# A change to a kernel

A Trainium2 kernel in Tile. Each change is traced through the code before it is run; then its result is given, and at the end why.

## The inputs

The reference program's inputs, by name, type and shape:

~~~text
x: float32 [32, 512, 32, 32]
L0_conv_w1: float32 [1024, 512]
L0_conv_w2: float32 [512, 1024]
L1_conv_kernels: float32 [512, 16, 3, 3]
L2_conv_in_w: float32 [512, 512]
L2_conv_in_b: float32 [512]
L2_conv_c1_w: float32 [256, 256]
L2_conv_c1_b: float32 [256]
L2_conv_c2_w: float32 [256, 256, 2, 2]
L2_conv_c2_b: float32 [256]
L2_conv_c3_w: float32 [256, 256, 2, 2]
L2_conv_c3_b: float32 [256]
L2_conv_out_w: float32 [512, 256]
L2_conv_out_b: float32 [512]
L2_conv_xw1: float32 [40, 256]
L2_conv_dtw1: float32 [256, 8]
L2_conv_dtb1: float32 [256]
L2_conv_Al1: float32 [256, 16]
L2_conv_Dv1: float32 [256]
L2_conv_g1: float32 [256]
L2_conv_be1: float32 [256]
L2_conv_xw2: float32 [40, 256]
L2_conv_dtw2: float32 [256, 8]
L2_conv_dtb2: float32 [256]
L2_conv_Al2: float32 [256, 16]
L2_conv_Dv2: float32 [256]
L2_conv_g2: float32 [256]
L2_conv_be2: float32 [256]
L2_conv_xw3: float32 [40, 256]
L2_conv_dtw3: float32 [256, 8]
L2_conv_dtb3: float32 [256]
L2_conv_Al3: float32 [256, 16]
L2_conv_Dv3: float32 [256]
L2_conv_g3: float32 [256]
L2_conv_be3: float32 [256]
L3_conv_w_offset: float32 [3, 1, 3]
L3_conv_w_deform: float32 [3]
L3_conv_b_deform: float32 []
~~~

## The kernel

This version passes the check below. Parts that the changes do not touch are left out, as marked.

~~~python
from contextlib import ExitStack
import concourse.bass as bass
import concourse.tile as tile
from concourse import mybir
from concourse._compat import with_exitstack
from concourse.masks import make_identity
F32 = mybir.dt.float32
BF16 = mybir.dt.bfloat16
AF = mybir.ActivationFunctionType
ALU = mybir.AluOpType
P = 128
CT = 4
HW = 1024
# ... lines 14 to 21 left out
HB = 512
# ... lines 23 to 27 left out
FRONT = (30.9, 63.6)
INPUTS = (109.0, 112.0)
Z = (86.2, 90.1)
DOWN = 114.3
LOWER = (11.8, 36.0)
FINE1 = (21.1, 47.3)
FINE0 = (55.2, 78.2)
OUTPUT = (112.5, 123.5)
BACK = (65.7, 148.5)
SPECTRA = (51.7, 128.4)
# ... lines 38 to 40 left out
FRONT_E = (45.0, 45.0)
INPUTS_E = 8.0
LOWER_E = (0.0, 24.0)
EVACUATE = 85.0
LN_LATE = 10.1
B_AHEAD, A_AHEAD, L_AHEAD, DB_AHEAD = 5.8, 5.9, 14.7, 1.3
# ... lines 47 to 53 stand in the diff
        self.kept = 0
        self.subs = {}
class Op:
    def __init__(self, seq, key, eng, dur, fn, size):
        self.seq, self.key, self.eng, self.dur, self.fn, self.size = seq, key, eng, dur, fn, size
        self.waits, self.users, self.acq, self.bufs = 0, [], [], []
        self.part = 0
        self.start = self.end = None
class Plan:
# ... lines 63 to 71 left out
    def op(self, eng, dur, fn, r=(), w=(), key=0.0, acq=(), size=0):
# ... lines 73 to 75 left out
        if eng == "PE":
            dur *= PE_RATE
        o = Op(len(self.ops), key, eng, dur, fn, size)
        o.cross = self.cross
        before, touched = {}, {}
# ... lines 81 to 110 left out
    def order(self):
# ... lines 112 to 120 left out
        ready = {e: [] for e in engines}
# ... lines 122 to 141 left out
        while events:
            now = events[0][0]
            touched = set()
            while events and events[0][0] <= now:
# ... lines 146 to 149 left out
                elif kind == 1:
                    touched.add(o)
# ... lines 152 to 164 left out
            while again:
                again = False
                for e in engines:
                    while idle[e] <= now and ready[e]:
                        _, _, o = heapq.heappop(ready[e])
# ... lines 170 to 203 left out
def between(order):
    pe = [o for o in order if o.eng == "PE"]
    ends = {}
    for i, o in enumerate(pe):
        for b in o.bufs:
            if b.kept:
                ends.setdefault((b, o.part), [i, i])[1] = i
    opens = {v[0]: k for k, v in ends.items()}
    spare, line = {}, []
    for i, (o, after) in enumerate(zip(pe[:-1], pe[1:])):
        if i in opens:
            line.append(opens[i])
        line = [b for b in line if ends[b][1] > i]
        gap = after.start - o.start - o.dur
        if line and gap > KEEP_MIN:
            b, part = max(line, key=lambda k: k[0].kept)
            lo = part * b.kept
# ... lines 221 to 235 stand in the diff
def kernel_body(ctx: ExitStack, tc: tile.TileContext, t: dict, out: bass.AP):
    nc = tc.nc
    x = t["x"]
    B = x.shape[0]
    const = ctx.enter_context(tc.tile_pool(name="const", bufs=1))
# ... lines 241 to 245 left out
    shapes = {
# ... lines 247 to 257 left out
        "xd": ([P, HB], F32, 1, False),
        "g2": ([P, 2, HB], F32, 4, False),
        "sx": ([P, 2, HW], F32, 1, False),
# ... lines 261 to 263 left out
        "dg": ([P, P], F32, 1, True),
        "sv": ([P, 16, 2], F32, 2, True),
        "dt": ([P, 2, HW], F32, 4, True),
        "cb": ([P, HW], F32, 2, True),
        "da": ([P, HW], F32, 2, True),
        "yv": ([P, HW], F32, 2, True),
        "yc": ([P, 256], F32, 1, True),
        "ln": ([P, 2, HB], F32, 1, True),
# ... lines 272 to 279 left out
    banks = {"mm": ([P, HB], 2, False), "pb": ([P, HW], 2, True), "y0": ([P, HB], 1, True), "y1b": ([P, HB], 1, True)}
    scratch = {
        "xr": ([P, CT, HW], 5), "xo": ([P, CT, HW], 3), "zs": ([2, P, HW], 4), "fs": ([2, P, HW], 4),
# ... lines 283 to 306 left out
    for w in tiles["sv"]:
# ... lines 308 to 356 left out
    sel_b = const.tile([96, 4, P], BF16, name="sel_b")
    none_b = const.tile([96, P], BF16, name="none_b")
    nc.vector.memset(none_b, 0.0)
    def bcast_load(name, n):
        w = const.tile([P, n], F32, name=f"w_{name}")
        later(w, t[name].to_broadcast([P, n]))
# ... lines 363 to 373 left out
    halves = [slice(h * HB, (h + 1) * HB) for h in range(2)]
    def flat(ap):
        names = " ".join("abcd"[: len(ap.shape) - 1])
        return ap.rearrange(f"p {names} -> p ({names})")
    def mm():
        return pl.buf("mm")
    def pe(fn, dur, r, w, key, acq=()):
        return pl.op("PE", dur, fn, r, w, key, acq)
    def act(fn, n, r, w, key, ptr=False, acq=()):
        return pl.op("ACT", t_act(n, ptr), fn, r, w, key, acq)
    def dve(fn, n, r, w, key, acq=()):
        return pl.op("DVE", t_dve(n), fn, r, w, key, acq)
    def pool(fn, n, r, w, key, acq=()):
        return pl.op("POOL", t_pool(n), fn, r, w, key, acq)
    def dma(fn, size, r, w, key, acq=()):
# ... lines 389 to 391 left out
    def bn(sm, o, src, key, read):
        for h in range(2):
            dve(
                lambda h=h: nc.vector.bn_stats(
                    sm.t[:, o + 6 * h : o + 6 * h + 6], src()[:, halves[h]]
                ),
                HB, read, [(sm, (o, h))], key,
# ... lines 399 to 405 stand in the diff
            lambda: nc.gpsimd.tensor_tensor(dst(), v(), mhalf[:, 0:n], ALU.pow), 240, bufs, bufs, key
        )
    def group_stats(mean, var, gm, rstd, q, w, key, read, write, n=CT):
        ps = mm()
# ... lines 410 to 414 left out
        act(lambda: nc.scalar.copy(gm(), ps.t[:, 0:n]), n, [ps], write, key)
        act(lambda: nc.scalar.activation(q(), q(), AF.Square), n, write, write, key)
        p2 = mm()
        def sums():
            nc.tensor.matmul(p2.t[:, 0:n], lhsT=gavg, rhs=q(), start=True, stop=False)
            nc.tensor.matmul(p2.t[:, 0:n], lhsT=gavg, rhs=var(), start=False, stop=True)
        pe(sums, 0.59, [*read, *write], [p2], key)
        dve(lambda: nc.vector.tensor_scalar_add(w(), p2.t[:, 0:n], 1e-5), n, [p2], write, key)
        root(rstd, w, n, write, key)
    def sigmoid_to(dst, v, e, n, read, write, key, bias=0.0):
        act(
            lambda: nc.scalar.activation(e(), v(), AF.Exp, scale=-1.0, bias=bias), n, read, write, key
        )
        act(lambda: nc.scalar.activation(e(), e(), AF.Copy, bias=1.0), n, write, write, key)
        dve(lambda: nc.vector.reciprocal(dst(), e()), n, write, write, key)
# ... lines 430 to 436 stand in the diff
        cw, ix, sf, w, in2 = pl.buf("cb"), pl.buf("cb"), pl.buf("xd"), pl.buf("wt"), pl.buf(None)
        dma(lambda: nc.sync.dma_start(cw.t[:, 0:512], flat(t["c1_w"])), P * 2048, [], [cw], key)
        dma(lambda: nc.sync.dma_start(ix.t, flat(t["in_wx"])), P * 4096, [], [ix], key)
        def in_all():
# ... lines 441 to 445 left out
        for i in range(0, len(late), 4):
            def go(part=late[i : i + 4]):
                for f in part:
                    f()
            pl.op("SP", 4 * T_DMA, go, [], [(ready, i)], key, size=P * 1024)
        dma(lambda: nc.sync.dma_start(sf.t[0:96], flat(t["sel_b"])), P * 2048, [], [sf], key)
        dve(lambda: nc.vector.tensor_copy(flat(sel_b), sf.t[0:96]), HB, [sf], [(ready, "b")], key)
        for k in range(CT):
            ps = mm()
            def product(ps=ps, k=k):
                for j in range(2):
                    nc.tensor.matmul(
                        ps.t[:, 0:256], lhsT=ix.t[:, j * HB + k * P : j * HB + (k + 1) * P],
# ... lines 459 to 463 left out
        ps = mm()
# ... lines 465 to 471 left out
        late_ = [(ready, i) for i in range(0, len(late), 4)]
        pe(biases, 0.6, [cw, *late_], [ps], key)
        dve(lambda: nc.vector.tensor_add(c_b[0], c_b[0], ps.t[:, 0:2]), 2, [ps, *late_], [(ready, "c")], key)
        for i, al in enumerate(A):
            act(lambda al=al: nc.scalar.activation(al, al, AF.Exp), 32, late_, [(ready, ("A", i))], key)
            act(lambda al=al: nc.scalar.mul(al, al, -1.0), 32, [(ready, ("A", i))], [(ready, ("A", i))], key)
        act(lambda: nc.scalar.mul(nb_def, nb_def, -1.0), 1, late_, [(ready, "d")], key)
        for i in range(3):
            for k in range(3):
                def tap(i=i, k=k):
                    o = band[:, i, 2 - k : 2 - k + P]
                    nc.vector.scalar_tensor_tensor(
                        o, in0=ident, scalar=w_off[:, 3 * i + k : 3 * i + k + 1], in1=o,
                        op0=ALU.mult, op1=ALU.add,
                    )
                dve(tap, P, [*late_, (ready, ("w", i))], [(ready, ("w", i))], key)
        for i in (1, 2):
            terms = (BE[1], BE[1], BE[0], BE[1]) if i == 1 else (BE[2], BE[2])
            pool(
                lambda i=i, z=terms: nc.gpsimd.tensor_add(besum[i], z[0], z[1]), 2, late_,
                [(ready, ("e", i))], key,
            )
            for z in terms[2:]:
                pool(
                    lambda i=i, z=z: nc.gpsimd.tensor_add(besum[i], besum[i], z), 2,
                    [(ready, ("e", i))], [(ready, ("e", i))], key,
                )
        return in2
    def spectra(b, k0, k1):
        for c in range(CT):
            key = k0 + (k1 - k0) * c / CT
            sx, sm = pl.buf("sx" if b else "dt"), pl.buf("sms")
            st = (stats[b][0], (b, c))
# ... lines 505 to 508 left out
            a, z = (sx, 0), [(sx, (1, h)) for h in range(2)]
            dma(
                lambda b=b, c=c, sx=sx: nc.sync.dma_start(sx.t[:, 0, :], xv[b, :, c, :]),
                P * HW * 4, [], [a], key,
            )
            dma(
                lambda b=b, c=c, sx=sx: nc.sync.dma_start(sx.t[:, 1, :], t["xt"][b, c]),
                P * HW * 4, [], z, key,
            )
            bn(sm, 0, lambda sx=sx: sx.t[:, 0, :], key, [a])
            gs = (sm, "g")
            group_stats(
                cols(12), cols(13), s(0), s(1), cols(14), cols(15), key, [(sm, (0, 2))], [gs, st], 1,
            )
            act(
                lambda b=b, c=c, sm=sm: nc.scalar.copy(stat(b)[:, 3:5, c], sm.t[:, 12:14]), 2,
                [(sm, (0, 2))], [st], key,
            )
            dve(
# ... lines 528 to 534 stand in the diff
                    ps = mm()
                    def turn(ps=ps, h=h, sx=sx):
                        for j in range(4):
                            i = (h * 4 + j) * P
                            nc.tensor.transpose(
                                ps.t[:, j * P : (j + 1) * P], sx.t[:, 0, i : i + P], ident
                            )
                    pe(turn, 0.8, [a], [ps], key)
                    act(
                        lambda ps=ps, h=h, sx=sx: nc.scalar.copy(sx.t[:, 1, halves[h]], ps.t), HB,
                        [ps], [z[h]], key,
                    )
                for h in range(2):
                    ps = mm()
                    def dcts(ps=ps, h=h, sx=sx):
                        for j in range(4):
                            i = (h * 4 + j) * P
                            nc.tensor.matmul(
                                ps.t[:, j * P : (j + 1) * P], lhsT=sx.t[:, 1, i : i + P], rhs=dct,
                                start=True, stop=True,
                            )
                    pe(dcts, 1.15, [z[h], st if step else (sm, (0, 2))], [ps], key)
                    if step == 0:
                        def put(ps=ps, h=h, sx=sx):
                            dst = sx.t[:, 0, :].rearrange("p (k r) -> p r k", k=IMG)
                            nc.scalar.copy(
                                dst[:, h * 16 : (h + 1) * 16, :],
                                ps.t.rearrange("p (r k) -> p r k", k=IMG),
                            )
                        act(put, 1000, [ps], [a], key, True)
                    else:
                        act(
                            lambda ps=ps, h=h, sx=sx, sm=sm, s=s: nc.scalar.activation(
# ... lines 568 to 580 stand in the diff
                        lambda sx=sx, sm=sm: nc.scalar.activation(
                            sx.t[:, 0, 0:IMG], sx.t[:, 0, 0:IMG], AF.Identity, bias=sm.t[:, 16:17]
                        ),
                        IMG, [gs, a], [a], key, True,
                    )
            g2 = (sm, "s")
            pool(
                lambda sm=sm: nc.gpsimd.tensor_add(sm.t[:, 24:26], sm.t[:, 20:22], sm.t[:, 22:24]), 2,
                [g2], [g2], key,
            )
            def tiny(o, i, by, f, op0, sm=sm, key=key, g2=g2):
                dve(
# ... lines 593 to 599 stand in the diff
            dve(
                lambda sm=sm: nc.vector.tensor_scalar_add(sm.t[:, 34:35], sm.t[:, 34:35], 1e-6), 1,
                [g2], [g2], key,
            )
            root(cols(35), cols(34), 1, [g2], key)
            tiny(36, 24, 35, -1.0 / HW, ALU.mult)
            act(
                lambda sm=sm, sx=sx: nc.scalar.activation(
# ... lines 608 to 614 stand in the diff
                    stat(b)[:, 2, c : c + 1], sm.t[:, 37:38], 1.0 / HW
                ),
                1, [g2], [st], key,
            )
    def weights(b, first="dt"):
        w = pl.buf("wt" if b else first)
        return w, lambda: w.t if b else w.t.rearrange("p a l -> p (a l)")
    def channel_weights(b0, n, key):
        sm = pl.buf("smw")
        sg = stats[b0][0]
        st = [(sg, (b, c)) for b in range(b0, b0 + n) for c in range(CT)]
        def hid(k):
            return sm.t[:, k * n : (k + 1) * n]
        for h in range(2):
            w, wf = weights(b0, "f1")
            dma(
                lambda wf=wf, h=h: nc.sync.dma_start(
                    wf().rearrange("p (c m) -> p c m", c=CT), t["w1"][:, :, h * HB : (h + 1) * HB]
# ... lines 633 to 636 left out
            for m in range(4):
                def up(wf=wf, ps=ps, m=m):
                    for c in range(CT):
                        nc.tensor.matmul(
                            ps.t[:, m * n : (m + 1) * n],
                            lhsT=wf()[:, c * HB + m * P : c * HB + (m + 1) * P],
                            rhs=sg.t[:, 0:n, 2, c], start=(c == 0), stop=(c == CT - 1),
                        )
                pe(up, 1.28, [w, *st], [ps], key)
# ... lines 646 to 651 left out
        for h in range(2):
            w, wf = weights(b0, ("y1", "sx")[h])
# ... lines 654 to 671 left out
            sigmoid_to(
# ... lines 673 to 675 left out
                [(sm, "e"), *st], key,
# ... lines 677 to 688 left out
    def front(b, S, k0, k1):
        xb = pl.buf("x")
        sm = pl.buf("smf")
        st = [(stats[b][0], (b, c)) for c in range(CT)]
# ... lines 693 to 712 left out
        sk, ps = pl.buf("smk"), mm()
        def blocks(ps=ps):
# ... lines 715 to 722 left out
        act(lambda ps=ps: nc.scalar.copy(sk.t[:, 0:48], ps.t[0:96, 0:48]), 48, [ps], [(sk, 0)], k0)
# ... lines 724 to 736 left out
        xr = S["xr"] = pl.buf("xr")
        sn = pl.buf("smn")
        for c in range(CT):
            key = k0 + (k1 - k0) * (c + 0.3) / (CT + 1)
# ... lines 741 to 750 left out
            act(
                lambda ps=ps, wk=wk: nc.scalar.copy(
# ... lines 753 to 756 left out
            pool(
                lambda wk=wk, c=c: g.tensor_mul(
                    wk.t[0:96], wk.t[0:96], by_block(0)[:, :, c : c + 1].to_broadcast([96, 4, 96])
# ... lines 760 to 764 left out
            pool(
                lambda c=c, centre=centre: g.tensor_mul(
                    centre(),
                    ident[32:64, 32:64].rearrange("p (o m) -> p o m", o=1).to_broadcast([32, 4, 32]),
                    by_block(2)[32:64, :, c : c + 1].to_broadcast([32, 4, 32]),
# ... lines 770 to 778 left out
            for h in range(2):
# ... lines 780 to 788 left out
                for n, dy in enumerate((1, 0, 2)):
# ... lines 790 to 800 left out
                                start=(n == 0), stop=(n == 2),
                            )
                    pe(conv, 1.12, [wk, pk], [ps], key, [xb])
                act(
                    lambda c=c, h=h, ps=ps: nc.scalar.activation(
# ... lines 806 to 819 stand in the diff
        def n_(i):
            return lambda: sn.t[:, 4 * i : 4 * i + 4]
        moments(n_, mean1, f(0), sn, key, [sm], st)
        gm, rstd, o2, q2, w2 = (n_(i) for i in range(4, 9))
        group_stats(f(0), n_(2), gm, rstd, q2, w2, key, [sn, *st], [sn])
        pool(lambda: g.tensor_mul(o2(), gm(), rstd()), 4, [sn], [sn], key)
        act(lambda: nc.scalar.activation(o2(), o2(), AF.Copy, scale=-1.0), 4, [sn], [sn], key)
        for c in range(CT):
            def xc(c=c):
                return xb.t[:, c, :]
            affine(xc, xc, col(rstd, c), col(o2, c), [sn, (xb, c)], [(xb, c)], key)
        S["hn"] = xb
    def dense(w, rhs, m, cols, reads, ps, key, acq=(), opened=False):
# ... lines 833 to 839 left out
    def down_conv(lv, f, side, S, key):
        n = side * side
        w, wf = weights(S["b"])
        dma(lambda: nc.sync.dma_start(wf(), flat(t[f"c{lv}_w"])), P * 8192, [], [w], key)
        fo = pl.buf(f"f{lv}")
        for m in range(2):
            ps = mm()
            for k in range(2):
                for q0 in (0, 2):
                    def part(m=m, k=k, q0=q0, ps=ps):
# ... lines 850 to 858 left out
                    pe(part, 2 * max(0.93 * t_mm(n), 0.285), [w, f], [ps], key, [fo])
            act(
                lambda m=m, ps=ps: nc.scalar.activation(
                    fo.t[:, m, :], ps.t[:, 0:n], AF.Identity, bias=c_b[lv - 1][:, m : m + 1]
# ... lines 863 to 865 left out
        S[lv] = fo
    def scan_inputs(S, k0, k1, kz, kd):
        def at(i):
            return k0 + (k1 - k0) * i
        xb = S["hn"]
        hn = [lambda c=c: xb.t[:, c, :] for c in range(CT)]
        xc = [(xb, c) for c in range(CT)]
        w = pl.buf("wt")
        dma(lambda: nc.sync.dma_start(w.t, in2_d), P * 8192, [in2, ready], [w], at(0) - 5)
        def in_w(k):
            return w.t[:, k * HB : (k + 1) * HB]
        zd = S["zs"] = pl.buf("zs")
        f1 = S[1] = pl.buf("f1")
        for m in range(2):
            for h, cols in enumerate(halves):
                ps = mm()
                dense(in_w, hn, m, cols, ([w], xc), ps, at(0.25 * (2 * m + h)), [f1])
                act(
# ... lines 884 to 886 left out
                    HB, [ps], [(f1, (m, h))], at(0.25 * (2 * m + h)), True,
                )
        fs = S["fs"] = pl.buf("fs")
# ... lines 890 to 894 left out
        gs = [pl.buf("g2") for _ in range(2)]
# ... lines 896 to 906 left out
        key = kz[1]
# ... lines 908 to 919 left out
    def prepare(lv, f, n, pre, k0, k1, gs, acq=()):
# ... lines 921 to 924 left out
        for h, s0 in enumerate(range(0, n, w)):
# ... lines 926 to 961 left out
            if n == HW:
                gs, parts = [pl.buf("g2") for _ in range(2)], []
# ... lines 964 to 984 left out
    def halfs(g, w):
        k = 1 if w == HB else 2
        return flat(g.t)[:, 0 : 2 * k * w].rearrange("p (i a l) -> p i a l", i=k, a=2)
# ... lines 988 to 994 left out
    def softplus(parts, key):
        once = dict.fromkeys((g, w) for g, _, _, w, *_ in parts)
        looked_up(
            "softplus",
            [
                (
# ... lines 1001 to 1003 left out
                    max(2 * w, HB) if w < HB else w,
# ... lines 1005 to 1027 left out
    def layer_norm(lv, yv, ybufs, to, tobufs, n, key):
        ln, ps = pl.buf("ln"), mm()
        def mean(ps, of, bufs):
            for d in range(2):
                pe(
# ... lines 1033 to 1035 left out
                    t_mm(n), bufs, [ps], key, [ln, *(b[0] for b in tobufs)],
# ... lines 1037 to 1039 left out
        mean(ps, yv, ybufs)
        for d in range(2):
            dve(lambda d=d: nc.vector.tensor_sub(yv(d), yv(d), ps.t[:, 0:n]), n, [ps, ybufs[d]], [ybufs[d]], key)
            act(lambda d=d: nc.scalar.activation(sq(d), yv(d), AF.Square), n, [ybufs[d]], [(ln, d)], key)
        p2 = mm()
        mean(p2, sq, [(ln, 0), (ln, 1)])
        act(
            lambda: nc.scalar.activation(sq(0), p2.t[:, 0:n], AF.Ln, bias=eps5), n, [p2], [(ln, 0)], key,
            True,
        )
        act(lambda: nc.scalar.activation(p2.t[:, 0:n], sq(0), AF.Exp, scale=-0.5), n, [(ln, 0)], [p2], key)
        for d in range(2):
            dve(
                lambda d=d: nc.vector.scalar_tensor_tensor(
# ... lines 1054 to 1060 stand in the diff
            for h in range(2):
                for a in range(2):
                    def go(d=d, h=h, a=a):
                        o = y1.t[:, d, halves[h]].rearrange("p (r a k b) -> p r a k b", a=2, k=16, b=2)
                        i = y2.t[:, d, :].rearrange("p (r k o) -> p r k o", k=16, o=1)
                        nc.gpsimd.tensor_add(
                            o[:, :, a], o[:, :, a],
                            i[:, 8 * h : 8 * h + 8].to_broadcast([P, 8, 16, 2]),
                        )
                    pool(go, 256, [(y1, (d, h)), (y2, d)], [(y1, (d, h))], key)
    def summed(ps, n, parts, below, side, reads, key, acq=()):
# ... lines 1072 to 1082 left out
        def go():
            o = ps.t[:, 0:n].rearrange("p (r a k b) -> p r a k b", a=2, k=k, b=2)
            i = below().rearrange("p (r k o) -> p r k o", k=k, o=1).to_broadcast([P, k, k, 2])
# ... lines 1086 to 1088 left out
    def scan(h, da, db, rev):
        v = [z[:, ::-1] if rev else z for z in (h, da, db)]
        nc.vector.tensor_tensor_scan(v[0], v[1], v[2], 0.0, ALU.mult, ALU.add)
    def skip_weights(lv, d, key):
        dg = pl.buf("dg")
        act(
            lambda: nc.scalar.activation(dg.t, ident, AF.Copy, scale=Dv[lv][:, d : d + 1]), P, [ready],
            [dg], key, True,
        )
        return dg
    class Clock:
        def __init__(self, b, u):
# ... lines 1101 to 1106 stand in the diff
        if rev:
            raised(S["y1"], S["y2"], ck.key())
        pl.cross = pl.CROSS
# ... lines 1110 to 1117 stand in the diff
                z = pl.buf("dt")
                dt.append(z)
                spread(
                    lambda z=z: z.t, lambda i, ch=ch: dd.t[:, ch, :].rearrange("a c l -> c a l"),
                    P * HW * 8, [(dd, (d, h)) for h in range(2)], [z], ck.key(L_AHEAD - q),
                )
            for n, k in enumerate(range(NS // NQ) if d == 0 else reversed(range(NS // NQ))):
                cb = cbs[k] if d and n < 2 else pl.buf("cb")
                if cb is not cbs.get(k):
                    cbs[k] = cb
                    spread(
                        lambda cb=cb: cb.t,
                        lambda i, k=k: cd.t[k * NQ + i : k * NQ + i + 1].to_broadcast([32, HW]),
# ... lines 1131 to 1133 left out
                for q in range(4):
                    g = d * 4 + q
                    pb, da, h = pl.buf("pb"), pl.buf("da"), pl.buf("h")
                    def bcast(pb=pb, k=k):
                        for cols in halves:
                            nc.tensor.matmul(
                                pb.t[:, cols], lhsT=sel_b[:, k, :], rhs=sb.t[:, cols],
# ... lines 1141 to 1143 left out
                    act(
                        lambda da=da, z=dt[q], k=k, g=g: nc.scalar.activation(
                            da.t, z.t[:, 1, :], AF.Exp, scale=A[lv][:, k, g : g + 1]
                        ),
                        HW, [dt[q]], [da], ck.key(A_AHEAD), True,
# ... lines 1149 to 1153 left out
                    pl.op(
                        "DVE", 2.21, lambda h=h, da=da, pb=pb: scan(h.t, da.t, pb.t, rev), [da, pb], [h],
# ... lines 1156 to 1160 left out
                    )
                    hs.append(h)
                    ck.u += 1
                for i, cols in enumerate(halves):
                    def add(i=i, cols=cols, hs=hs, acc=acc, n=n):
# ... lines 1166 to 1172 stand in the diff
            yv.append(y)
            dma(
                lambda y=y, d=d: nc.sync.dma_start(y.t, f.t[d]), P * HW * 4, [(f, d)],
                [(y, 0), (y, 1)], ck.key(8),
            )
            dg = skip_weights(lv, d, ck.key(8))
            for i, cols in enumerate(halves):
                pe(
                    lambda i=i, cols=cols, acc=acc, y=y, dg=dg: nc.tensor.matmul(
                        acc[i].t, lhsT=dg.t, rhs=y.t[:, cols], start=False, stop=True
                    ),
                    t_mm(HB), [dg, (y, i)], [acc[i]], ck.key(2),
                )
                act(
                    lambda i=i, cols=cols, acc=acc, y=y: nc.scalar.copy(y.t[:, cols], acc[i].t), HB,
                    [acc[i]], [(y, i)], ck.key(3),
                )
        pl.cross = pl.BESIDE
        if not rev:
            S["y1"] = pl.buf("y1")
        y1 = S["y1"]
        for i, cols in enumerate(halves):
# ... lines 1195 to 1200 left out
            layer_norm(
                lv, yc, yb, yc if rev else yo, yb if rev else ob, HB, ck.key() + (0.0 if rev else LN_LATE)
# ... lines 1203 to 1205 left out
            g = pl.buf("g2")
            for d in range(2):
                dma(
                    lambda d=d, g=g, cols=cols: nc.sync.dma_start(g.t[:, d, :], S["zs"].t[d, :, cols]),
                    P * 2048, [(S["zs"], (d, i)), yb[d]], [(g, d)], ck.key(),
                )
                pool(
                    lambda d=d, yo=yo, yc=yc: nc.gpsimd.tensor_add(yo(d), yo(d), yc(d)), HB,
                    [yb[d], ob[d]], [ob[d]], ck.key(),
                )
                pool(
                    lambda d=d, yo=yo, g=g: nc.gpsimd.tensor_mul(yo(d), yo(d), g.t[:, d, :]), HB,
                    [ob[d], (g, d)], [ob[d]], ck.key(),
                )
    def both(lv, f, pre, ysum, below, n, ck):
        sb, cd, dd = pre.pop(f"{lv}_{n}")
        pl.cross = pl.CROSS
        nk = HW // (4 * n)
        cb = pl.buf("cb")
        def cbv():
            return cb.t[:, 0 : 4 * n].rearrange("p (k l) -> p k l", k=4)
        spread(
            cbv,
            lambda i: cd.t.rearrange("(k i) l -> i k l", i=NQ)[i : i + 1].to_broadcast([32, 4, n]),
# ... lines 1230 to 1237 stand in the diff
            return z.rearrange("p (k q l) -> p k q l", k=nk, q=4)
        o = [P, nk, 4, n]
        for d in range(2):
            dt = pl.buf("dt")
            def quads(a, dt=dt):
# ... lines 1243 to 1249 left out
            for k0 in range(0, 4, nk):
                pb = pl.buf("pb")
                def bcast(pb=pb, k0=k0):
                    for h in range(2):
                        if nk == 1:
                            src = sb.t.rearrange("p (o l) -> p o l", o=1).to_broadcast([96, 2, n])
                            nc.tensor.matmul(
                                pb.t[:, halves[h]].rearrange("p (o l) -> p o l", o=2),
                                lhsT=sel_b[:, k0, :], rhs=src, start=True, stop=True,
                            )
                            continue
                        for k in range(h * nk // 2, (h + 1) * nk // 2):
                            src = sb.t.rearrange("p (o l) -> p o l", o=1).to_broadcast([96, 4, n])
                            nc.tensor.matmul(
                                pieces(pb.t)[:, k, :, :], lhsT=sel_b[:, k0 + k, :], rhs=src,
                                start=True, stop=True,
                            )
                pe(bcast, 0.55 if nk == 1 else 0.58, [sb], [pb], ck.key(CB_AHEAD))
                dve(
                    lambda pb=pb, quads=quads: nc.vector.tensor_mul(
                        pieces(pb.t),
                        quads(0).rearrange("p (o q) l -> p o q l", o=1).to_broadcast(o),
# ... lines 1272 to 1275 left out
                if nk > 1:
                    pr = pl.buf("da")
                    pool(
                        lambda pr=pr, quads=quads, k0=k0, d=d: nc.gpsimd.tensor_mul(
                            pieces(pr.t),
                            quads(1).rearrange("p (o q) l -> p o q l", o=1).to_broadcast(o),
                            A[lv][:, k0 : k0 + nk, d * 4 : d * 4 + 4]
                            .rearrange("p k (q o) -> p k q o", o=1).to_broadcast(o),
# ... lines 1284 to 1286 left out
                da, sv = pl.buf("da"), pl.buf("sv")
                def ends(da=da):
                    return pieces(da.t).rearrange("p k q l -> p (k q) l")
                if nk > 1:
                    act(
                        lambda da=da, pr=pr: nc.scalar.activation(da.t, pr.t, AF.Exp), HW, [pr], [(da, 0)],
                        ck.key(6),
                    )
                else:
                    for q in range(4):
                        g = d * 4 + q
                        act(
                            lambda da=da, quads=quads, q=q, g=g, k0=k0: nc.scalar.activation(
                                pieces(da.t)[:, 0, q, :], quads(1)[:, q, :], AF.Exp,
                                scale=A[lv][:, k0, g : g + 1],
# ... lines 1302 to 1318 stand in the diff
                    pl.op(
                        "DVE", 2.21, lambda h=h, da=da, pb=pb, r=r: scan(h.t, da.t, pb.t, r == 1),
                        [da, pb], [h], ck.key(),
                    )
                    pool(
                        lambda h=h, k0=k0: nc.gpsimd.tensor_mul(
                            pieces(h.t), pieces(h.t),
                            cbv()[:, k0 : k0 + nk, :].rearrange("p k (o l) -> p k o l", o=1).to_broadcast(o),
                        ),
                        HW, [h, cb], [h], ck.key(),
                    )
                    def add(h=h, r=r, k0=k0, d=d):
                        for k in range(nk):
                            for q in range(4):
# ... lines 1333 to 1350 stand in the diff
        for r in range(2):
            act(
                lambda r=r: nc.scalar.copy(yvv()[:, :, r, :], accv(r)[:, :, 0:n]), 2 * n, [acc[r]],
                [(y, 0), (y, 1)], ck.key(E_AHEAD),
            )
# ... lines 1356 to 1359 left out
        layer_norm(lv, yd, yb, yd, yb, 2 * n, ck.key())
        for d in range(2):
# ... lines 1362 to 1367 left out
            act(
                lambda d=d, ps=ps: nc.scalar.activation(
                    ysum.t[:, d, :], ps.t[:, 0:n], AF.Identity, bias=besum[lv][:, d : d + 1]
# ... lines 1371 to 1373 left out
    def coarse(S, pre, ck):
        y3, y2 = pl.buf("y3"), pl.buf("y2")
        both(2, S[3], pre, y3, None, 64, ck)
        both(1, S[2], pre, y2, y3, 256, ck)
        S["y2"] = y2
    def output(S, k0, k1):
        y1 = S["y1"]
        sm = S["smb"] = pl.buf("smb")
        xo = S["xo"] = pl.buf("xo")
        st = [(stats[S["b"]][0], (S["b"], c)) for c in range(CT)]
        def v(i):
            return lambda: sm.t[:, 4 * i : 4 * i + 4]
        near = lambda: stat(S["b"])[:, 0, :]
        act(
            lambda: nc.scalar.activation(v(4)(), near(), AF.Copy, scale=-1.0), 4, st, [(sm, "b")], k0
        )
        for m in range(CT):
            key = k0 + (k1 - k0) * m / CT
            xt, g = pl.buf("t4" if S["b"] < B - 1 else "h"), pl.buf("g2")
            dma(
                lambda m=m, xt=xt: nc.sync.dma_start(xt.t, S["xr"].t[:, m, :]), P * HW * 4,
                [(S["xr"], m), (y1, (0, 0))], [xt], key,
            )
            for h, cols in enumerate(halves):
                ps = mm()
                dense(
                    lambda k: out_w[:, k, :], [lambda d=d: y1.t[:, d, :] for d in range(2)], m, cols,
                    ([xt], [(y1, (d, h)) for d in range(2)]), ps, key, [g],
                )
                act(
                    lambda m=m, h=h, ps=ps, g=g: nc.scalar.activation(
# ... lines 1405 to 1411 stand in the diff
                [(g, 0), (g, 1), xt], [xt], key,
            )
            act(
                lambda m=m, xt=xt, g=g: nc.scalar.activation(
# ... lines 1416 to 1422 stand in the diff
                key,
            )
        g = nc.gpsimd
        inv = 1.0 / HW
        pool(lambda: g.tensor_add(v(1)(), v(0)(), v(1)()), 4, [sm], [sm], k1)
        act(lambda: nc.scalar.activation(v(1)(), v(1)(), AF.Copy, scale=inv), 4, [sm], [sm], k1)
        act(lambda: nc.scalar.activation(v(2)(), v(2)(), AF.Copy, scale=inv), 4, [sm], [sm], k1)
        pool(lambda: g.tensor_add(v(0)(), v(1)(), near()), 4, [sm, *st], [sm], k1)
        pool(lambda: g.tensor_mul(v(1)(), v(1)(), v(1)()), 4, [sm], [sm], k1)
        pool(lambda: g.tensor_sub(v(2)(), v(2)(), v(1)()), 4, [sm], [sm], k1)
    def back(b, S, k0, k1):
        sm, xo = S["smb"], S["xo"]
        def at(i):
            return k0 + (k1 - k0) * i
# ... lines 1437 to 1447 left out
        pool(
            lambda: g.tensor_mul(
                wy().rearrange("p (i c) -> p i c", i=3),
                yv().rearrange("p (o c) -> p o c", o=1).to_broadcast([P, 3, CT]),
                w_def.rearrange("p (i o) -> p i o", o=1).to_broadcast([P, 3, CT]),
# ... lines 1453 to 1455 left out
        for i in range(3):
            key = at(0.2 + 0.6 * i / 3)
            ps, gts = mm(), [pl.buf("g2") for _ in range(2)]
            def places(ps=ps, i=i):
                for c in range(CT):
                    nc.tensor.matmul(
                        ps.t[:, c * P : (c + 1) * P], lhsT=posbase[:, 3, c : c + 1].to_broadcast([P, P]),
                        rhs=ident, start=(c == 0), stop=False,
                    )
                for c in range(CT):
                    m0, m1 = int(c == 0), P + 2 - int(c == CT - 1)
                    nc.tensor.matmul(
                        ps.t[:, c * P - 1 + m0 : c * P - 1 + m1], lhsT=yv()[:, c : c + 1].to_broadcast([P, P]),
# ... lines 1469 to 1471 left out
            for j in range(CT):
                act(
# ... lines 1474 to 1476 left out
                    HB, [ps], [(gts[j // 2], j % 2)], key, True,
                )
            for gt in gts:
                act(
                    lambda gt=gt: nc.scalar.activation(flat(gt.t), flat(gt.t), AF.Relu, bias=1.0, scale=-1.0),
# ... lines 1482 to 1484 left out
            def contract(pr=pr, gts=gts, i=i):
                for j in range(CT):
                    nc.tensor.matmul(
                        pr.t[32 * j : 32 * j + 32, :],
                        lhsT=wy()[:, CT * i + j : CT * i + j + 1].to_broadcast([P, 32]),
# ... lines 1490 to 1492 left out
            act(
                lambda pr=pr, gt=gts[0]: nc.scalar.copy(gt.t[:, 0, :], pr.t), HB, [pr], [(gts[0], 0)], key,
# ... lines 1495 to 1503 left out
            if i == 0:
                act(lambda pt=pt: nc.scalar.copy(av(), pt.t[:, 0:CT]), 4, [pt], [(sm, "v")], key)
# ... lines 1506 to 1514 left out
        for c in range(CT):
            xt = pl.buf("t4" if b < B - 1 else "h")
            dma(
                lambda c=c, xt=xt: nc.sync.dma_start(xt.t, xo.t[:, c, :]), P * HW * 4, [(xo, c), *a_],
                [xt], at(0.9),
            )
            affine(
                lambda xt=xt: xt.t, lambda xt=xt: xt.t, lambda c=c: s()[:, c : c + 1],
                lambda c=c: o()[:, c : c + 1], [*a_, xt], [xt], at(0.9),
            )
            dma(lambda c=c, xt=xt: nc.sync.dma_start(ov[b, :, c, :], xt.t), P * HW * 4, [xt], [], at(0.9))
    groups, b = [], 0
    while b < B:
        n = min(1 if b < 2 else 2 if b < 4 else GROUP, B - b)
        groups.append((b, n))
        b += n
    def weights_for(b):
        for b0, n in groups:
            if b0 == b:
                sg = pl.buf("sg")
                stats.update({b0 + i: (sg, i) for i in range(n)})
                k = [-400.0, -350.0, -350.0] if b == 0 else [-60.0, -20.0, -20.0]
# ... lines 1537 to 1563 stand in the diff
        softplus(parts, k1)
        coarse(st[b], pre[b], ck)
    in2 = constants(-390.0)
    begin(0)
    level(0, 0, -255.0, -240.0)
    begin(1)
# ... lines 1570 to 1595 stand in the diff
    with tc.manual_schedule():
        for o in order:
            for b in o.acq:
                b.t = tiles[b.ring][b.slot]
            o.fn()
            n, b, lo = spare.get(o, (0, None, 0))
            for _ in range(n):
                nc.tensor.matmul(
                    b.t[:, lo : lo + b.kept], lhsT=none_b, rhs=flat(sel_b)[:, 0 : b.kept], start=False, stop=False
                )
def layout(inputs):
# ... lines 1607 to 1611 left out
    B = a["x"].shape[0]
    r = {"x": np.ascontiguousarray(a["x"].reshape(B, 512, HW))}
    q = a["x"].reshape(B, CT, P, HW // P, P).transpose(0, 1, 4, 3, 2)
    r["xt"] = np.ascontiguousarray(q).reshape(B, CT, P, HW)
    r["w1"] = tiled(a["L0_conv_w1"].T)
    r["w2"] = tiled(a["L0_conv_w2"].T)
    xp = np.zeros((B, 512, 1 + 34 * WIDE + 1), np.float32)
    xp[:, :, 1 + WIDE : 1 + 33 * WIDE].reshape(B, 512, IMG, WIDE)[..., :IMG] = a["x"].reshape(
        B, 512, IMG, IMG
# ... lines 1621 to 1654 left out
    r["sel_b"] = np.zeros((3, 32, 4, P), f)
    r["sel_b"][:, :NS] = e
    r["sel_b"] = r["sel_b"].reshape(96, 4, P)
# ... lines 1658 to 1679 left out
~~~

## The check

Each version is built for the chip and then run in the instruction-level simulator with its race detector on. The run must end, and the outputs must be finite and agree with the reference within bounds. A version can fail by a data race, a semaphore race, a deadlock, NaN or inf, wrong values, a read of memory that it has not written, or a refusal by the build. The simulator fills memory that was never written with NaN and refuses most reads of bytes that still belong to an earlier tile. Tile gives a tile its slot at its first write; tiles of one tag take their slots in the order in which the code first writes them, while other ready work may be reordered; a deadlock over slots is found when the kernel is built.

## Change 1, to the kernel above

~~~diff
--- before.py
+++ after.py
@@ -47,7 +47,8 @@
 C_AHEAD, Y_AHEAD, F_AHEAD, E_AHEAD = 5.0, 2.0, 8.0, 3.0
 CC_AHEAD, CL_AHEAD, CA_AHEAD, CP_AHEAD = 5.0, 7.0, 6.0, 6.0
 CB_AHEAD, CD_AHEAD = 5.8, 1.3
-PE_RATE = 0.9
+PE_RATE = 1.0
+O_AHEAD = 6.0
 class Buf:
     def __init__(self, ring, tile_=None):
         self.ring, self.t, self.key, self.left, self.slot = ring, tile_, None, 0, None
@@ -221,15 +222,19 @@
             spare[o] = int(gap * KEEP_SHARE / (KEEP_UNIT * b.kept / HB)), b, lo
     return spare
 KEEP_MIN, KEEP_SHARE, KEEP_UNIT = 0.3, 0.8, 0.213
+STAGES = ("FRONT", "INPUTS", "DOWN", "LOWER", "FINE1", "FINE0", "OUTPUT", "BACK", "SPECTRA", "WEIGHTS")
+PHASE = {n: (0.0, 0.0, 0.0, 0.0) for n in STAGES}
+FIRST = {n: (0.0, 0.0, 0.0, 0.0, 0.0, 0.0) for n in STAGES}
+FINAL = {n: (0.0, 0.0, 0.0) for n in STAGES}
 T_DMA = 0.42
 T_TABLE = 1.3
 BASE_SET = "natural_log_exp_and_others"
 def t_mm(n, count=1):
     return count * (0.06 + 1.02 * n / 512)
 def t_dve(n):
-    return 0.11 + n / 970
+    return 0.06 + n / 957
 def t_act(n, ptr=False):
-    return 0.125 + n / 1180 + (0.06 if ptr else 0.0) + (0.06 if n > 1000 else 0.0)
+    return 0.125 + n / 1180 + (0.06 if ptr else 0.0)
 def t_pool(n):
     return (0.12 + 2.16 * n / 1000) if n > 50 else 0.16 if n else 0.08
 @with_exitstack
@@ -399,7 +404,7 @@
             )
         dve(
             lambda: nc.vector.bn_aggr(sm.t[:, o + 12 : o + 14], sm.t[:, o : o + 12]),
-            8, [(sm, (o, 0)), (sm, (o, 1))], [(sm, (o, 2))], key,
+            8 + 55, [(sm, (o, 0)), (sm, (o, 1))], [(sm, (o, 2))], key,
         )
     def root(dst, v, n, bufs, key):
         pool(
@@ -430,7 +435,7 @@
     def affine(dst, src, s, o, r, w, key):
         act(
             lambda: nc.scalar.activation(dst(), src(), AF.Identity, bias=o(), scale=s()),
-            HW, r, w, key, True,
+            HW + 90, r, w, key, True,
         )
     ready = pl.buf(None)
     def constants(key):
@@ -528,7 +533,7 @@
                 lambda sm=sm, b=b, c=c: nc.vector.tensor_scalar(
                     sm.t[:, 16:17], stat(b)[:, 0, c : c + 1], -2.0 * IMG, None, ALU.mult
                 ),
-                1, [st], [gs], key,
+                1 + 55, [st], [gs], key,
             )
             for step in range(2):
                 for h in range(2 * step):
@@ -568,13 +573,13 @@
                                 sx.t[:, 0, halves[h]], ps.t, AF.Copy, scale=s(1)(),
                                 accum_out=sm.t[:, 20 + 2 * h : 21 + 2 * h],
                             ),
-                            HB, [ps, st], [(sx, (0, h)), (sm, "s")], key, True,
+                            HB + 70, [ps, st], [(sx, (0, h)), (sm, "s")], key, True,
                         )
                         act(
                             lambda ps=ps, h=h, sx=sx, sm=sm, s=s: nc.scalar.activation(
                                 ps.t, ps.t, AF.Square, scale=s(1)(), accum_out=sm.t[:, 21 + 2 * h : 22 + 2 * h]
                             ),
-                            HB, [ps, st], [ps, (sm, "s")], key, True,
+                            HB + 70, [ps, st], [ps, (sm, "s")], key, True,
                         )
                 if step == 0:
                     act(
@@ -593,7 +598,7 @@
                     lambda: nc.vector.tensor_scalar(
                         sm.t[:, o : o + 1], sm.t[:, i : i + 1], sm.t[:, by : by + 1], f, op0, ALU.mult
                     ),
-                    1, [g2], [g2], key,
+                    1 + 55, [g2], [g2], key,
                 )
             tiny(26, 24, 24, -1.0 / HW, ALU.mult)
             tiny(34, 26, 25, 1.0 / HW, ALU.add)
@@ -608,7 +613,7 @@
                     sx.t[:, 0, :], sx.t[:, 0, :], AF.Identity, bias=sm.t[:, 36:37],
                     scale=sm.t[:, 35:36], accum_out=sm.t[:, 37:38],
                 ),
-                HW, [g2, (sx, (0, 0)), (sx, (0, 1))], [a, (sx, (0, 0)), (sx, (0, 1)), g2], key, True,
+                HW + 170, [g2, (sx, (0, 0)), (sx, (0, 1))], [a, (sx, (0, 0)), (sx, (0, 1)), g2], key, True,
             )
             act(
                 lambda sm=sm, b=b, c=c: nc.scalar.mul(
@@ -806,14 +811,14 @@
                         xb.t[:, c, halves[h]], ps.t, AF.Identity, bias=o()[:, c : c + 1],
                         accum_out=sn.t[:, 4 * h + c : 4 * h + c + 1],
                     ),
-                    HB, [ps, sm], [(xb, c), (sn, (0, c, h))], key, True,
+                    HB + 70, [ps, sm], [(xb, c), (sn, (0, c, h))], key, True,
                 )
                 act(
                     lambda c=c, h=h, ps=ps: nc.scalar.activation(
                         ps.t, ps.t, AF.Square, bias=q()[:, c : c + 1],
                         accum_out=sn.t[:, 8 + 4 * h + c : 9 + 4 * h + c],
                     ),
-                    HB, [ps, sm], [ps, (sn, (1, c, h))], key, True,
+                    HB + 70, [ps, sm], [ps, (sn, (1, c, h))], key, True,
                 )
             dma(lambda c=c: nc.sync.dma_start(xr.t[:, c, :], xb.t[:, c, :]), P * HW * 4, [(xb, c)], [(xr, c)], key)
         key = k0 + (k1 - k0) * (CT + 0.5) / (CT + 1)
@@ -1054,7 +1059,7 @@
                     to(d), in0=yv(d), scalar=G[lv][:, d : d + 1], in1=p2.t[:, 0:n],
                     op0=ALU.mult, op1=ALU.mult,
                 ),
-                n, [p2, ybufs[d]], [tobufs[d]], key,
+                n + 55, [p2, ybufs[d]], [tobufs[d]], key,
             )
     def raised(y1, y2, key):
         for d in range(2):
@@ -1101,6 +1106,13 @@
             self.b, self.u = b, u
         def key(self, ahead=0):
             return 100.0 * self.b + 100.0 * (self.u - ahead) / UNITS
+    def opening(acc, key):
+        for b in acc:
+            b.kept = HB
+            pe(
+                lambda b=b: nc.tensor.matmul(b.t, lhsT=none_b, rhs=flat(sel_b), start=True, stop=False),
+                0.22, [], [b], key,
+            )
     def fine(lv, f, pre, S, rev, ck):
         sb, cd, dd = pre.pop(f"{lv}_{HW}")
         pl.cross = pl.BESIDE
@@ -1110,8 +1122,7 @@
         yv, cbs = [], {}
         for d in range(2):
             acc = [pl.buf("y0"), pl.buf("y1b")]
-            for b in acc:
-                b.kept = HB
+            opening(acc, ck.key(O_AHEAD))
             dt = []
             for q in range(4):
                 ch = slice((d * 4 + q) * 32, (d * 4 + q + 1) * 32)
@@ -1166,7 +1177,7 @@
                         for q in range(4):
                             nc.tensor.matmul(
                                 acc[i].t[q * 32 : (q + 1) * 32, :], lhsT=sel_y, rhs=hs[q].t[:, cols],
-                                start=(n == 0), stop=False,
+                                start=False, stop=False,
                             )
                     pe(add, 1.3, hs, [acc[i]], ck.key(Y_AHEAD))
             y = pl.buf("yv")
@@ -1230,8 +1241,7 @@
             P * 4 * n * 4, [cd], [cb], ck.key(CC_AHEAD),
         )
         acc = [pl.buf("y0"), pl.buf("y1b")]
-        for b in acc:
-            b.kept = n if n == 256 else 0
+        opening(acc, ck.key(O_AHEAD))
         def accv(r):
             return acc[r].t.rearrange("p (d l) -> p d l", d=2)
         def pieces(z):
@@ -1302,17 +1312,20 @@
                             ),
                             n, [(dt, 1)], [(da, q)], ck.key(6), True,
                         )
-                pool(
-                    lambda sv=sv, ends=ends: nc.gpsimd.tensor_copy(sv.t[:, 0 : 4 * nk, 0:1], ends()[:, :, 0:1]),
-                    4, [da], [sv], ck.key(6),
-                )
-                pool(lambda ends=ends: nc.gpsimd.memset(ends()[:, :, 0:1], 0.0), 0, [sv], [da], ck.key(6))
+                act(
+                    lambda sv=sv, ends=ends: nc.scalar.copy(sv.t[:, 0 : 4 * nk, 0:1], ends()[:, :, 0:1]),
+                    4 * nk, [da], [sv], ck.key(6),
+                )
+                act(
+                    lambda sv=sv, ends=ends: nc.scalar.copy(ends()[:, :, 0:1], sv.t[:, 0 : 4 * nk, 1:2]),
+                    4 * nk, [sv], [da], ck.key(6),
+                )
                 for r in range(2):
                     h = pl.buf("h")
                     if r:
                         dve(
-                            lambda sv=sv, ends=ends: nc.vector.tensor_copy(
-                                ends()[:, :, 0 : n : n - 1], sv.t[:, 0 : 4 * nk, :]
+                            lambda sv=sv, ends=ends: nc.vector.tensor_max(
+                                ends()[:, :, 0 : n : n - 1], sv.t[:, 0 : 4 * nk, :], sv.t[:, 0 : 4 * nk, :]
                             ),
                             8 * nk, [sv], [da], ck.key(),
                         )
@@ -1333,18 +1346,18 @@
                                 nc.tensor.matmul(
                                     accv(r)[q * 32 : (q + 1) * 32, d, 0:n], lhsT=sel_y,
                                     rhs=pieces(h.t)[:, k, q, :],
-                                    start=(k0 + k == 0), stop=False,
+                                    start=False, stop=False,
                                 )
-                    pe(add, 0.6 if nk == 1 else 0.69, [h], [acc[r]], ck.key(Y_AHEAD)).part = d
+                    pe(add, 0.6 if nk == 1 else 0.69, [h], [acc[r]], ck.key(Y_AHEAD))
                     ck.u += 1
             dg = skip_weights(lv, d, ck.key(F_AHEAD))
             for r in range(2):
                 pe(
                     lambda r=r, d=d, dg=dg: nc.tensor.matmul(
-                        accv(r)[:, d, 0:n], lhsT=dg.t, rhs=f.t[:, d, :], start=False, stop=True
+                        accv(r)[:, d, 0:n], lhsT=dg.t, rhs=f.t[:, d, :], start=False, stop=(d == 1)
                     ),
                     max(t_mm(n), 0.29), [f, dg], [acc[r]], ck.key(Y_AHEAD),
-                ).part = d
+                )
         y = pl.buf("yv" if n > 64 else "yc")
         def yvv():
             return y.t[:, 0 : 4 * n].rearrange("p (d r l) -> p d r l", d=2, r=2)
@@ -1405,7 +1418,7 @@
                         g.t[:, h, :], ps.t, AF.Identity, bias=out_b[:, m : m + 1],
                         accum_out=sm.t[:, 4 * h + m : 4 * h + m + 1],
                     ),
-                    HB, [ps], [(g, h), (sm, (0, m, h))], key, True,
+                    HB + 70, [ps], [(g, h), (sm, (0, m, h))], key, True,
                 )
             pool(
                 lambda xt=xt, g=g: nc.gpsimd.tensor_add(xt.t, xt.t, flat(g.t)), HW,
@@ -1416,7 +1429,7 @@
                     flat(g.t), xt.t, AF.Square, bias=v(4)()[:, m : m + 1],
                     accum_out=sm.t[:, 8 + m : 9 + m],
                 ),
-                HW, [xt, (sm, "b")], [(g, 0), (g, 1), (sm, (1, m))], key, True,
+                HW + 170, [xt, (sm, "b")], [(g, 0), (g, 1), (sm, (1, m))], key, True,
             )
             dma(
                 lambda m=m, xt=xt: nc.sync.dma_start(xo.t[:, m, :], xt.t), P * HW * 4, [xt], [(xo, m)],
@@ -1537,27 +1550,42 @@
                 for i in range(n):
                     if b > 1:
                         p0 = 100.0 * (b - 3 - n + i)
-                        k = [max(p0 + v, -20.0) for v in SPECTRA] + [100.0 * (b - 3) + SPECTRA[1]]
-                    spectra(b0 + i, k[0], k[1])
-                channel_weights(b0, n, k[2])
+                        k = [
+                            -20.0 if b0 + i < 7 else p0 + SPECTRA[0],
+                            -20.0 if b0 + i < 6 else p0 + SPECTRA[1],
+                            100.0 * (b - 3) + SPECTRA[1],
+                        ]
+                    m = moved("SPECTRA", b0 + i)
+                    spectra(b0 + i, k[0] + m, k[1] + m)
+                channel_weights(b0, n, k[2] + moved("WEIGHTS", b0))
+    def moved(n, b):
+        k = PHASE[n][b % 4]
+        if b < len(FIRST[n]):
+            return k + FIRST[n][b]
+        return k + (FINAL[n][b - B] if B - b <= len(FINAL[n]) else 0.0)
     st, pre = [{"b": b} for b in range(B)], [{} for _ in range(B)]
     def begin(b):
         if b >= B:
             return
         weights_for(b)
         if b == 0:
-            front(b, st[b], -340.0, -310.0)
+            m = moved("FRONT", 0)
+            front(b, st[b], -340.0 + m, -310.0 + m)
             scan_inputs(st[b], -310.0, -300.0, (Z_0, Z_0), DOWN_0)
             return
         p0 = 100.0 * (b - 2)
         e = 1.0 if b < OWN else 0.5 if b == OWN else 0.0
-        f, i = e * FRONT_E[0], e * INPUTS_E
+        f, i = e * FRONT_E[0] + moved("FRONT", b), e * INPUTS_E + moved("INPUTS", b)
         front(b, st[b], p0 + f + FRONT[0], p0 + f + FRONT[1])
         p0 += i
-        scan_inputs(st[b], p0 + INPUTS[0], p0 + INPUTS[1], (p0 + Z[0], p0 + Z[1]), p0 + DOWN)
+        scan_inputs(st[b], p0 + INPUTS[0], p0 + INPUTS[1], (p0 + Z[0], p0 + Z[1]), p0 + DOWN + moved("DOWN", b))
     def level(lv, b, k0, k1):
+        m = moved("FINE1" if lv else "FINE0", b)
+        k0, k1 = k0 + m, k1 + m
         prepare(lv, st[b][1], HW, pre[b], k0, k1, None)
     def lower(b, k0, k1, ck):
+        m = moved("LOWER", b)
+        k0, k1 = k0 + m, k1 + m
         gs = [pl.buf("g2") for _ in range(2)]
         parts = prepare(2, st[b][3], 64, pre[b], k0, k0 + 0.25 * (k1 - k0), gs[:1], gs)
         parts += prepare(1, st[b][2], 256, pre[b], k0 + 0.25 * (k1 - k0), k1, gs[1:])
@@ -1570,26 +1598,28 @@
     for b in range(B):
         S, p0 = st[b], 100.0 * b
         own = b < OWN
-        u = -32 if own else 0
+        u = (-28 if b else -32) if own else 0
         if own:
             p0 += 100.0 * u / UNITS
         fine(0, S["fs"], pre[b], S, False, Clock(b, u))
         if own:
             k = LOWER_E if b else LOWER_0
             p1 = p0 if b else 0.0
-            lower(b, p1 + k[0], p1 + k[1], Clock(b, u + 32))
+            lower(b, p1 + k[0], p1 + k[1], Clock(b, u + 33))
         elif b + 1 < B:
             lower(b + 1, p0 + LOWER[0], p0 + LOWER[1], Clock(b, 32))
         level(1, b, p0 + FINE1[0], p0 + FINE1[1])
-        fine(1, S["fs"], pre[b], S, True, Clock(b, u + 52))
+        fine(1, S["fs"], pre[b], S, True, Clock(b, u + (54 if own else 52)))
         if own and b + 1 == OWN and b + 1 < B:
             lower(b + 1, p0 + 65.0, p0 + 85.0, Clock(b, u + 87))
         begin(b + 2)
         if b + 1 < B:
             q0 = p0 if b + 1 < OWN else 100.0 * b
             level(0, b + 1, q0 + FINE0[0], q0 + FINE0[1])
-        output(S, p0 + OUTPUT[0], p0 + OUTPUT[1])
-        back(b, S, p0 + BACK[0], p0 + BACK[1])
+        m = moved("OUTPUT", b)
+        output(S, p0 + OUTPUT[0] + m, p0 + OUTPUT[1] + m)
+        m = moved("BACK", b)
+        back(b, S, p0 + BACK[0] + m, p0 + BACK[1] + m)
     order = pl.order()
     nc.plan = pl
     spare = between(order)
~~~

### Trace

1. The hunks in order.
 - Constants: `PE_RATE` 1.0, new `O_AHEAD = 6.0`.
 - New tables `STAGES`, `PHASE`, `FIRST`, `FINAL`, all zeros; new `t_dve` and `t_act` models.
 - `bn_aggr`, `affine`, `spectra`, `front`, `layer_norm`, `output`: only the planned sizes grow.
 - New `opening(acc, key)`: sets `kept` and adds one PE matmul per accumulator in tags `y0` and `y1b`, reading `none_b` and `sel_b`.
 - `fine`: calls `opening`; the adds use `start=False`.
 - `both`: calls `opening`; the edge copy and edge zero move from POOL to ACT; `tensor_copy` becomes `tensor_max`; the adds use `start=False`; `.part` is dropped; `stop` only at `d == 1`.
 - `weights_for`, `moved`, `begin`, `level`, `lower` and the main loop: keys shift, clocks become `u + 33` and `u + 54`, and `u` is -28 for own `b > 0`.

2. Durations and keys. These alter the plan's order, not operands. Does `moved` index out of range? For `b < 6` it uses `FIRST[n][b]`, six entries. For later `b` it uses `FINAL[n][b - B]` only if `B - b <= 3`, so the index is -3 to -1 in a three-entry tuple. `PHASE[n][b % 4]` has four entries. `begin` returns at `b >= B` before any call. The names used, `SPECTRA`, `WEIGHTS`, `FRONT`, `INPUTS`, `DOWN`, `FINE0`, `FINE1`, `LOWER`, `OUTPUT` and `BACK`, all stand in `STAGES`. Closed by that tuple.

3. The edge columns in `both`. With nk=4 the copies touch `sv.t[:, 0:16, 0:1]`; with nk=1, `sv.t[:, 0:4, 0:1]`. The second ACT copy takes zeros from `sv.t[:, 0:4*nk, 1:2]`. Who wrote column 1? No printed line of `both` does, but the unchanged semantics at `r == 1` put column 1 into `ends()` at index n-1, where the reversed scan starts and needs a zero. So column 1 has to hold zero already; the loop `for w in tiles["sv"]:` has its body left out. Nothing in the change writes column 1, so the zero source stays valid.

4. `tensor_max` with both inputs the same `sv` slice returns that slice, shape [P, 4nk, 2], matching `0 : n : n - 1` (two columns). Both inputs are SBUF and start in one quadrant, so the Trainium skill's hang for VectorE inputs in different quadrants does not arise. ACT to ACT through `sv` and `da`: the plan lists `[da], [sv]` then `[sv], [da]`, and Tile makes the semaphores from the accesses. No fault.

5. Accumulation arithmetic. In `fine`, `opening` writes a zero product over [128, 512] with `start=True`: one 2 KiB bank, four quadrants. Per the Trainium skill's PSUM page, that clears the bits of the bank on the quadrants written, then sets them for every output column. The first add (n=0, k=0, q=0..3) is now `start=False` and adds to zero; so do n=1 and n=3; the `dg` matmul ends the group. In `both`, d=0 and d=1 occupy columns 0..255 and 256..511; with n=64 only the first 64 of each half are used. Both halves were opened by the one matmul, so the d=1 group no longer needs its own start. The sums hold provided the opening's product is zero.

6. Spare matmuls. `ends` is keyed by `(b, o.part)`; part stays 0, `kept = HB`, hence `lo = 0` and a [P, 512] slice, exactly the bank. They also read `none_b` and `flat(sel_b)`, and now begin after the opening. They too add zero only if `sel_b` is finite.

7. Shapes of the opening: `none_b` is [96, 128] bf16, `flat(sel_b)` is [96, 512] bf16, `b.t` is [128, 512] fp32. K is 96 on both sides. Legal.

8. Who writes `sel_b` before the first opening? `none_b` is set at once by `nc.vector.memset(none_b, 0.0)`, outside the plan. The printed writer of `sel_b` is a planned op: the DMA into `sf`, then `dve(lambda: nc.vector.tensor_copy(flat(sel_b), sf.t[0:96]), HB, [sf], [(ready, "b")], key)`. The opening is planned as `0.22, [], [b], key`: its read list is empty, so no edge from `(ready, "b")` reaches it.

9. Can another edge hold it? `b` is a fresh buffer from `pl.buf("y0")` or `pl.buf("y1b")`. For b=0, d=0 in `fine(0, ...)` it is the first user of a ring with one slot, so no earlier holder exists. Its key is 100 * (-32 - 6) / UNITS, later than the -390 of `constants`, yet against the ops of `constants` the key orders the heap only: `while idle[e] <= now and ready[e]: _, _, o = heapq.heappop(ready[e])`. At time 0 the PE is idle, and its other first jobs (`product`, `turn`, `biases`) wait on DMAs or on chains behind them. The opening is the sort of op ready with nothing before it. Lines 170 to 203, which could hold an op back, are left out.

10. Previously, was that order supplied indirectly? The first writer of the accumulators was `add`, which reads `hs`, which come from scans reading `pb`, `da` and `dt`, all downstream of loads and `prepare`. Spare matmuls came after that opening add. The change moves the first touch ahead of that chain and gives no wait in its place.

11. What follows at emission? `for o in order: ... o.fn()` issues in planned order under `tc.manual_schedule()`. A matmul emitted before the `tensor_copy` gets no read-after-write wait, because the write has not yet been issued. It then streams 96 x 512 bf16 of `sel_b` that nothing has written. Memory never written is NaN, and zero weights times NaN is NaN, so the bank would be poisoned if the read were let through.

12. Slots and order of `y0`/`y1b`. `fine` spends 32 units, `both` 4 (n=64) plus 16 (n=256). Own openings fall at u-6, u+10, then u+27 and u+31 for the lower levels, then u+48 for `fine(1)`. These rise in code order, so no inverted hold on the single slot appears.

13. Weighing. The certain-looking fault is the opening of `fine(0)` for b=0, which reads `sel_b` with no planned dependency on its only printed writer, and is ready from the start. It would be met first as a read of unwritten memory, ahead of any NaN at the output. The doubt is whether unseen scheduler or constant lines delay it or initialise `sel_b`. The `sv`, `tensor_max` and accumulation changes look sound. The forecast is a read of never-written memory.

Verdict before the run: it reads memory that it has not written, or goes out of bounds (chance of passing: 30 in 100).

### Result

The version read memory that it had not written, or went out of bounds.

~~~text
RuntimeError: Attempt to read data for sbuf tensor sel_b_209 (id: 95) accessed memory that's uninitialized
~~~

## Trying a fix

Step 8 found this: `sel_b_209` is the tile `sel_b`, which `opening` reads through `flat(sel_b)` with an empty read list. The repair supplies the edge from `(ready, "b")`, the key of its `tensor_copy`; spare matmuls follow the opening and inherit it.

~~~diff
--- before.py
+++ after.py
@@ -1112,5 +1112,5 @@
             pe(
                 lambda b=b: nc.tensor.matmul(b.t, lhsT=none_b, rhs=flat(sel_b), start=True, stop=False),
-                0.22, [], [b], key,
+                0.22, [(ready, "b")], [b], key,
             )
     def fine(lv, f, pre, S, rev, ck):
~~~

Every opening, in `fine` and in `both`, now follows the `tensor_copy` that fills `sel_b`, so emission puts the write first and Tile makes the wait. `constants` runs before any `opening` call, so the writer is already recorded. The risks are a changed plan order around the single slots of `y0` and `y1b`, and a later fault in the `sv` edge copies or accumulation that this read hid. The printed keys and arithmetic look sound, so a pass is likely. Chance of passing: 77 in 100.

The patched version passed the check.

The run confirms that an opening ordered after the copy into `sel_b` passes; it was not run on a chip. The patch cures the fault by naming a buffer that the lambda really reads. It gives up only an opening planned before that copy. `bcast` in `both` also reads `sel_b` and lists only `[sb]`; naming `(ready, "b")` there would give that read its own edge in place of the longer chain it now relies on. No run tested the change's other hunks alone.

## Why change 1 failed

The rule is read from the printed calls and the heap loop: the plan orders an op behind the earlier conflicting uses of the buffers in its lists and behind earlier holders of a ring slot it takes, and the key ranks ops already in the heap. Lines 81 to 110 and 170 to 203, which could show more, are left out; the pass with one added list entry bears the rule out. Before the change the accumulators were first touched by `add`, whose `hs` descend from `scan_inputs`, where the weight load reads `[in2, ready]`. On a chip the order is equally missing; whether stale bytes spoil the zero product depends on their contents.

The trace in hindsight. The forecast was right, and by the right cause. Steps 8 and 9 decided it. Some side clauses need correcting, and none touches the cause. In step 5 the adds of `fine` for n=1 to n=3 do not add to zero: they add to the running sum, and they had `start=False` before the change. In step 10 the scans do not read `dt`: they list `[da, pb]`, and `dt` reaches them through the activation that makes `da`. Recounted: `fine` 2*4*4 = 32 units, taking four `k` trips as `sel_b` has; `both` 4 for n=64 and 16 for n=256; own openings at u-6, u+10, u+27, u+31, u+48 and u+64, the last (`fine(1)` at d=1) left out of step 12.

The result settles the doubt of steps 9 and 13 that unseen scheduler or constant lines might delay the opening or initialise `sel_b`: they do not. Step 3 rested on the left-out body of `for w in tiles["sv"]:`. The patched version passed with the `sv`, `tensor_max` and `start=False` edits untouched, so in the simulator they hold together. Step 11's NaN in the bank was never reached; the read was refused first.

To carry over. When an op is added to a hand-built plan, compare every tensor with a planned writer that its lambda reads with its read list; an op whose list lacks one can be emitted before that writer unless another edge already orders it, as the longer chain did for `add` here.
